# Grouped construction of the weighted fp16 high and low halves through a shared fp32 staging buffer, with the work divided over three engines and the head of the kernel reordered

A Trainium2 kernel in raw Bass, reviewed for correctness before it was run.

## The reference

~~~python
import numpy as np
import jax
import jax.numpy as jnp
def _softmax(x, axis=-1):
    return jax.nn.softmax(x, axis=axis)
def _gelu(x):
    return jax.nn.gelu(x, approximate=True)
def _silu(x):
    return jax.nn.silu(x)
def _sigmoid(x):
    return jax.nn.sigmoid(x)
def _layernorm(x, axis=-1, eps=1e-05):
    m = jnp.mean(x, axis=axis, keepdims=True)
    v = jnp.var(x, axis=axis, keepdims=True)
    return (x - m) / jnp.sqrt(v + eps)
def _scatter_add(tgt, idx, src, axis=0):
    return tgt.at[idx].add(src)
def _segment_sum(src, seg, n):
    return jax.ops.segment_sum(src, seg, n)
kernel_name = 'mk_adj_resnorm_d1_adj_r2_22cf1c'
def setup_inputs(seed: int=0):
    np.random.seed(seed)
    _w = jnp.asarray
    def _rec_inputs():
        import jax
        import jax.numpy as jnp
        _gk = jax.random.key(seed)
        x = -0.0005207 + 1.001 * jax.random.normal(jax.random.fold_in(_gk, 1), (8192, 128), jnp.float32)
        _w = (1.0 + jnp.arange(8192, dtype=jnp.float32)) ** (-0.5)
        _w = _w / _w.mean()
        _pij = jnp.clip(0.00195312 * _w[:, None] * _w[None, :], 0.0, 1.0)
        _a = jax.random.uniform(jax.random.fold_in(_gk, 2), (8192, 8192)) < _pij
        adj = _a.astype(jnp.int32)
        return (x, adj)
    x, adj = _rec_inputs()
    def _L0_gnn_setup():
        import jax, jax.numpy as jnp
        import numpy as np
        N = 4096
        D_IN = 128
        D_OUT = 128
        NEG_INF = -9000000000000000.0
        key = jax.random.key(seed)
        k1, k2, k3, k4 = jax.random.split(key, 4)
        node_features = jax.random.normal(k1, (N, D_IN), dtype=jnp.float32)
        adjacency_matrix = jax.random.randint(k2, (N, N), 0, 2, dtype=jnp.int32)
        W = jax.random.normal(k3, (D_OUT, D_IN), dtype=jnp.float32) / np.sqrt(D_IN)
        b_W = jnp.zeros((D_OUT,), dtype=jnp.float32)
        a_vec = jax.random.normal(k4, (2 * D_OUT,), dtype=jnp.float32) / np.sqrt(2 * D_OUT)
        b_a = jnp.zeros((1,), dtype=jnp.float32)
        return {'node_features': node_features, 'adjacency_matrix': adjacency_matrix, 'W': W, 'b_W': b_W, 'a_vec': a_vec, 'b_a': b_a}
    _L0_gnn_all = _L0_gnn_setup()
    _L0_gnn_in = {k: v for k, v in _L0_gnn_all.items() if k in ('W', 'b_W', 'a_vec', 'b_a')}
    del _L0_gnn_all
    return {'x': x, 'adj': adj, 'L0_gnn_W': _L0_gnn_in['W'], 'L0_gnn_b_W': _L0_gnn_in['b_W'], 'L0_gnn_a_vec': _L0_gnn_in['a_vec'], 'L0_gnn_b_a': _L0_gnn_in['b_a']}
def reference(x, adj, L0_gnn_W, L0_gnn_b_W, L0_gnn_a_vec, L0_gnn_b_a):
    import jax
    import jax.numpy as jnp
    def _L0_gnn_ref(node_features, adjacency_matrix, W, b_W, a_vec, b_a):
        import jax, jax.numpy as jnp
        import numpy as np
        N = 4096
        D_IN = 128
        D_OUT = 128
        NEG_INF = -9000000000000000.0
        h = node_features @ W.T + b_W
        a1, a2 = (a_vec[:D_OUT], a_vec[D_OUT:])
        e = (h @ a1)[:, None] + (h @ a2)[None, :] + b_a[0]
        e = jnp.where(e > 0, e, 0.2 * e)
        scores = jnp.where(adjacency_matrix > 0, e, jnp.float32(NEG_INF))
        attention = jax.nn.softmax(scores, axis=1)
        h_prime = attention @ h
        return h_prime
    x = _layernorm(x + _L0_gnn_ref(x, adj, L0_gnn_W, L0_gnn_b_W, L0_gnn_a_vec, L0_gnn_b_a), axis=-1)
    return x
_drawn_inputs = setup_inputs
def setup_inputs(seed=0):
    import zlib
    import numpy as np
    out = dict(_drawn_inputs(seed))
    spreads = {'L0_gnn_b_W': (0.0, 0.1)}
    factors = {}
    for name, (base, spread) in spreads.items():
        noise = np.random.default_rng([zlib.crc32(name.encode()), seed]).standard_normal(out[name].shape)
        drawn = base * np.exp(spread * noise) if base else spread * noise
        out[name] = jnp.asarray(drawn.astype(out[name].dtype))
    for name, factor in factors.items():
        out[name] = (out[name] * factor).astype(out[name].dtype)
    return out
~~~

## The kernel before

This version passed the check below.

~~~python
import concourse.bass as bass
from concourse import mybir
from concourse.alu_op_type import AluOpType as ALU
from contextlib import ExitStack
P = 128
F32, F16, U8, U32, I8 = (mybir.dt.float32, mybir.dt.float16, mybir.dt.uint8, mybir.dt.uint32, mybir.dt.int8)
I32, F8 = mybir.dt.int32, mybir.dt.float8e4
ACT = mybir.ActivationFunctionType
AX = mybir.AxisListType
RMAX = bass.bass_isa.ReduceOp.max
D = 128
Q = 4
SLOPE = 0.2
EARLY = 14
X_LOADS = 4
HEAD = 12
EPS = 1e-5
EDGE = 0x78
POS, NEG = 0x38, 0x40
NEG_SCALE = 0.5
WORD = 0x01010101
W_TOP = 2.0 ** 15
TINY = 1e-30
POOL_STEPS = 5
TAIL_STEPS = 2
def gat_kernel(nc, x, adj, w_in, b_w, a_vec, b_a, out, s_lin):
    N = x.shape[0]
    QC = N // Q
    NB = QC // P
    KT = NB * 4
    BLOCKS = N // P
    PAIRS = BLOCKS // 2
    SLAB = 2
    SLABS = 2
    SC = SLAB * QC
    SW = SC // 4
    RING = 4
    DA = D + 1
    DS = D + 2
    MV = 2 * DA
    ctx = ExitStack()
    with ctx:
        def sb(name, shape, dt):
            return ctx.enter_context(nc.sbuf_tensor(name, shape, dt))
        def sem(name):
            return ctx.enter_context(nc.semaphore(name))
        adj_ring = sb("adj_ring", [P, RING, SC], I32)
        mask_words = sb("mask_words", [P, KT * P], U32)
        turned = sb("turned", [P, 2, SW], U32)
        w_parts = sb("w_parts", [P, KT, 2, MV], F16)
        s2_row = sb("s2_row", [P, QC], F32)
        edge = sb("edge", [P, 2, SC], U8)
        sign = sb("sign", [P, 2, SC], I8)
        scaled = sb("scaled", [P, 2, MV], F32)
        both = sb("both", [P, 2, MV], F32)
        num = sb("num", [P, 2, D], F32)
        x_blk = sb("x_blk", [P, 2, D], F32)
        y_blk = sb("y_blk", [P, 2, D], F32)
        o_blk = sb("o_blk", [P, 2, D], F32)
        h_mean = sb("h_mean", [P, D], F32)
        den = sb("den", [P, 2, 4], F32)
        rest = sb("rest", [P, 2, D], F32)
        minus_half = sb("minus_half", [P, 1], F32)
        stats = sb("stats", [P, 2, 6], F32)
        mv = sb("mv", [P, 2, 4], F32)
        s1_stripe = sb("s1_stripe", [P, N // 32], F32)
        u_row = sb("u_row", [P, 8, BLOCKS], F32)
        a_col = sb("a_col", [P, 2], F32)
        bw_col = sb("bw_col", [P, 1], F32)
        ba_sb = sb("ba_sb", [1, 1], F32)
        v_col = sb("v_col", [P, 6, KT], F32)
        tops = sb("tops", [P, 20], F32)
        top_all = sb("top_all", [P, 8], F32)
        psum = ctx.enter_context(nc.psum_tensor("psum", [P, 8, 512], F32))
        early = sign[:, :, :].bitcast(F32).rearrange("p u n -> p (u n)")
        sizes = [0, D, DS, DS, DS, 2 * KT, N // P, N // 32, P, P, P]
        starts = [sum(sizes[:n + 1]) for n in range(len(sizes))]
        w_sb, wt, bias_row, bias_all, s_col, s1_lin, s1_rep, s1_blk, ident, ones = (early[:, a:b] for a, b in zip(starts, starts[1:]))
        bias_row, s1_blk = bias_row[0:1], s1_blk[0:BLOCKS]
        s_col = s_col.rearrange("p (w t) -> p w t", w=2)
        s1_lin = s1_lin.rearrange("p (h i) -> p h i", h=2)
        s1_rep = s1_rep.rearrange("p (h q i) -> p h q i", h=2, q=Q)
        masks = mask_words[:, :].rearrange("p (u m b s i) -> p u m b s i", u=2, m=2, b=NB, s=4)
        masks8 = mask_words[:, :].bitcast(F8).rearrange("p (u m n) -> p u m n", u=2, m=2)
        x_all = adj_ring[:, 2:4, :].bitcast(F32).rearrange("p u n -> p (u n)").rearrange("p (b k d) -> p b k d", b=NB, k=4)
        hs = x_all.rearrange("p b k d -> p (b k) d")
        xt = adj_ring[:, 1, :].bitcast(F32).rearrange("p (u n) -> p u n", u=SC // 512)
        edge32 = edge[:, :, :].bitcast(U32)
        sign32 = sign[:, :, :].bitcast(U32)
        acc = lambda u, m: psum[:, 2 * u + m, 0:MV]
        ps_xt = lambda g: psum[:, g % 2, :]
        ps_h = lambda g: psum[:, 2 + 2 * (g % 2):4 + 2 * (g % 2), :].rearrange("p a (b n) -> p (a b) n", b=2)
        ps_small = psum[:, 6, :]
        ps_mean = psum[:, 7, 0:D]
        adj_in = [sem(f"adj_in{r}") for r in range(RING)]
        x_in, wts_in, x_blk_in, out_done = [sem(f"x_in{c}") for c in range(X_LOADS)], sem("wts_in"), [sem(f"x_blk_in{u}") for u in range(2)], [sem(f"out_done{u}") for u in range(2)]
        s_out, s2_row_in, s1_lin_in = sem("s_out"), sem("s2_row_in"), sem("s1_lin_in")
        consts, ident0 = sem("consts"), sem("ident0")
        pool_step, den_done, rest_done, rden_done = sem("pool_step"), sem("den_done"), sem("rest_done"), sem("rden_done")
        wt_ps, wt_sb, bias_ps, bias_sb = sem("wt_ps"), sem("wt_sb"), sem("bias_ps"), sem("bias_sb")
        xt_ps, xt_sb, h_ps, h_sb, s_sb = sem("xt_ps"), sem("xt_sb"), sem("h_ps"), sem("h_sb"), sem("s_sb")
        vchain, top_red, aug_hi, aug_lo, mean_ps, mean_sb = sem("vchain"), sem("top_red"), sem("aug_hi"), sem("aug_lo"), sem("mean_ps"), sem("mean_sb")
        v_arg, v_exp, v_scaled, w_hi, w_lo = sem("v_arg"), sem("v_exp"), sem("v_scaled"), [sem(f"w_hi{m}") for m in range(2)], sem("w_lo")
        s1_spread, s1_ps, s1_set, u_arg, u_exp, u_set = sem("s1_spread"), sem("s1_ps"), sem("s1_set"), sem("u_arg"), sem("u_exp"), sem("u_set")
        edge_done, sign_done, code_done, turn_done, mask_done = sem("edge_done"), sem("sign_done"), sem("code_done"), sem("turn_done"), sem("mask_done")
        acc_done, scaled_done, both_done, num_done, y_done, norm_done = (sem(n) for n in ("acc_done", "scaled_done", "both_done", "num_done", "y_done", "norm_done"))
        h_top, tail = sem("h_top"), sem("tail")
        carried = {e: sem(f"carried_{n}") for n, e in (("pool", nc.gpsimd.engine), ("pe", nc.tensor.engine), ("dve", nc.vector.engine))}
        block = ctx.enter_context(nc.Block())
        x_tiles = x.rearrange("(q b c k) d -> q c b (k d)", q=Q, b=NB, c=32)
        adj_rows = adj.rearrange("(r s i) (q n) -> q i r s n", s=SLAB, i=32, q=Q)
        s_tiles = s_lin.rearrange("w (q b c k) -> w q c b k", q=Q, b=NB, c=32)
        def quad(q):
            return slice(32 * q, 32 * q + 32)
        def at_least(eng, semaphore, value, first):
            if not first or value > 0:
                eng.wait_ge(semaphore, value)
        def carry(eng):
            eng.sem_inc(carried[eng.engine], 1)
        @block.sync
        def _(sp):
            def slab_in(pair, i, first):
                slab = pair * 4 + i
                if not first:
                    sp.wait_ge(edge_done, slab - RING + 1)
                for q in range(Q):
                    sp.dma_start(adj_ring[quad(q), i, :].rearrange("p (s n) -> p s n", s=SLAB),
                                 adj_rows[q, :, bass.ds(slab, 1), :, :].rearrange("i r s n -> i (r s) n")).then_inc(adj_in[i], 16)
            for c in range(X_LOADS):
                part = slice(c * NB // X_LOADS, (c + 1) * NB // X_LOADS)
                for q in range(Q):
                    sp.dma_start(x_all[quad(q), part].rearrange("p b k d -> p b (k d)"), x_tiles[q, :, part]).then_inc(x_in[c], 16)
            slab_in(0, 0, True)
            sp.wait_ge(h_sb, NB)
            sp.wait_ge(s_sb, NB)
            for w in range(2):
                for q in range(Q):
                    sp.dma_start(s_tiles[w, q], s_col[quad(q), w, :].rearrange("p (b k) -> p b k", k=4)).then_inc(s_out, 16)
            sp.wait_ge(s_out, 2 * Q * 16)
            for q in range(Q):
                sp.dma_start(s2_row[quad(q), :], s_lin[1:2, q * QC:(q + 1) * QC].to_broadcast([32, QC])).then_inc(s2_row_in, 16)
            sp.dma_start(s1_lin[:], s_lin[0].rearrange("(h s i) -> s h i", h=2, i=32)).then_inc(s1_lin_in, 16)
            sp.dma_start(s1_blk[:], s_lin[0].rearrange("(n p) -> n p", p=P)).then_inc(s1_lin_in, 16)
            slab_in(0, 1, True)
            for i in range(2):
                sp.wait_ge(w_lo, (i + 1) * KT)
                sp.wait_ge(mean_ps, i + 1)
                slab_in(0, 2 + i, True)
            with sp.Fori(1, PAIRS) as pair:
                for i in range(4):
                    slab_in(pair, i, False)
        @block.gpsimd
        def _(pool):
            nc.gpsimd.memset(ident[:], 0.0).then_inc(ident0, 1)
            nc.gpsimd.memset(ones[:], 1.0).then_inc(consts, 1)
            nc.gpsimd.memset(minus_half[:], -0.5).then_inc(consts, 1)
            pool.wait_ge(ident0, 1)
            nc.gpsimd.affine_select(out=ident[:], in_=ident[:], compare_op=ALU.not_equal, fill=1.0, base=0,
                                    pattern=[[-1, P]], channel_multiplier=1).then_inc(consts, 1)
            pool.wait_ge(vchain, 3)
            nc.gpsimd.partition_all_reduce(top_all[:, 0:3], tops[:, 0:3], P, RMAX).then_inc(top_red, 1)
            pool.wait_ge(v_scaled, 2)
            for t in range(KT):
                nc.gpsimd.tensor_scalar(w_parts[:, t, 1, 0:D], hs[:, t, :], v_col[:, 5, t:t + 1], 1.0,
                                        ALU.mult, ALU.mult).then_inc(w_hi[1], 1)
            pool.wait_ge(mean_sb, 1)
            def sums(pair, u):
                blk = pair * 2 + u
                def step(ins, n):
                    ins.then_inc(pool_step, 1)
                    pool.wait_ge(pool_step, blk * POOL_STEPS + n)
                    carry(pool)
                pool.wait_ge(both_done, blk + 1)
                step(nc.gpsimd.tensor_tensor(den[:, u, 0:1], both[:, u, D:DA], both[:, u, MV - 1:MV], ALU.add), 1)
                nc.gpsimd.tensor_scalar(den[:, u, 1:2], den[:, u, 0:1], TINY, top_all[:, 4:5], ALU.max, ALU.mult).then_inc(den_done, 1)
                step(nc.gpsimd.tensor_scalar(den[:, u, 2:3], den[:, u, 0:1], 0.0, None, ALU.is_equal), 2)
                nc.gpsimd.tensor_tensor(num[:, u, :], both[:, u, 0:D], both[:, u, DA:MV - 1], ALU.add).then_inc(num_done, 1)
                step(nc.gpsimd.tensor_scalar(rest[:, u, :], h_mean[:], den[:, u, 2:3], 1.0, ALU.mult, ALU.mult), 3)
                pool.wait_ge(x_blk_in[u], (pair + 1) * 16)
                nc.gpsimd.tensor_tensor(rest[:, u, :], rest[:, u, :], x_blk[:, u, :], ALU.add).then_inc(rest_done, 1)
            def norm(pair, u):
                blk = pair * 2 + u
                def step(ins, n):
                    ins.then_inc(pool_step, 1)
                    pool.wait_ge(pool_step, blk * POOL_STEPS + n)
                    carry(pool)
                pool.wait_ge(y_done, blk + 2)
                carry(pool)
                step(nc.gpsimd.tensor_scalar(mv[:, u, 2:3], mv[:, u, 1:2], EPS, 1.0, ALU.add, ALU.mult), 4)
                step(nc.gpsimd.tensor_tensor(mv[:, u, 3:4], mv[:, u, 2:3], minus_half[:], ALU.pow), 5)
                nc.gpsimd.tensor_scalar(o_blk[:, u, :], y_blk[:, u, :], mv[:, u, 0:1], mv[:, u, 3:4],
                                        ALU.subtract, ALU.mult).then_inc(norm_done, 1)
            def store(pair, u):
                blk = pair * 2 + u
                pool.wait_ge(norm_done, blk + 1)
                pool.dma_start(out[bass.ds(blk * P, P), :], o_blk[:, u, :]).then_inc(out_done[u], 16)
            def both_blocks(pair, first):
                for u in range(2):
                    sums(pair, u)
                    if not first:
                        pool.wait_ge(out_done[u], pair * 16)
                    norm(pair, u)
                    store(pair, u)
            both_blocks(0, True)
            with pool.Fori(1, PAIRS) as pair:
                both_blocks(pair, False)
            for u in range(2):
                pool.wait_ge(out_done[u], PAIRS * 16)
        @block.scalar
        def _(act):
            act.dma_start(w_sb[:], w_in).then_inc(wts_in, 16)
            act.dma_start(a_col[:], a_vec.rearrange("(c o) -> o c", c=2), allow_slow_non_contiguous=True).then_inc(wts_in, 16)
            act.dma_start(bw_col[:], b_w.rearrange("(o c) -> o c", c=1), allow_slow_non_contiguous=True).then_inc(wts_in, 16)
            act.dma_start(bias_row[0:1, 0:D], b_w.rearrange("(c o) -> c o", c=1)).then_inc(wts_in, 16)
            act.dma_start(ba_sb[:], b_a.rearrange("(c o) -> c o", c=1)).then_inc(wts_in, 16)
            for g in range(NB):
                act.wait_ge(xt_ps, g + 1)
                if g >= 2:
                    act.wait_ge(h_ps, g - 1)
                nc.scalar.copy(xt[:, g % 2, :], ps_xt(g)).then_inc(xt_sb, 1)
            act.wait_ge(v_arg, 1)
            nc.scalar.activation(v_col[:, 2, :], v_col[:, 0, :], ACT.Exp).then_inc(v_exp, 1)
            nc.scalar.activation(v_col[:, 3, :], v_col[:, 0, :], ACT.Exp, scale=SLOPE).then_inc(v_exp, 1)
            def high(tiles):
                for t in tiles:
                    nc.scalar.mul(w_parts[:, t, 0, 0:D], hs[:, t, :], v_col[:, 4, t:t + 1]).then_inc(w_hi[0], 1)
            act.wait_ge(v_scaled, 2)
            high(range(0, HEAD))
            act.wait_ge(s2_row_in, Q * 16)
            act.wait_ge(s1_set, 1)
            def signs(blk, u, sl, first):
                slab = blk * SLABS + sl
                at_least(act, code_done, slab - 1, first)
                for s in range(SLAB):
                    col = slab * SLAB + s
                    nc.scalar.activation(sign[:, sl, s * QC:(s + 1) * QC], s2_row[:], ACT.Sign,
                                         bias=s1_stripe[:, bass.ds(col, 1)]).then_inc(sign_done, 1)
            def rows_of_block():
                act.wait_ge(mean_ps, 2)
                nc.scalar.mul(h_mean[:], ps_mean, 1.0 / N).then_inc(mean_sb, 1)
                act.wait_ge(u_arg, 1)
                nc.scalar.activation(u_row[:, 4:6, :], u_row[:, 2:4, :], ACT.Exp).then_inc(u_exp, 1)
            def scale(blk, u):
                act.wait_ge(acc_done, blk + 1)
                nc.scalar.mul(scaled[:, u, :], acc(u, 0), u_row[:, 4, bass.ds(blk, 1)]).then_inc(scaled_done, 1)
            def load_x(blk, u, first):
                if not first:
                    act.wait_ge(y_done, blk)
                act.dma_start(x_blk[:, u, :], x[bass.ds(blk * P, P), :]).then_inc(x_blk_in[u], 16)
            def iteration(pair):
                for u in range(2):
                    blk = pair * 2 + u
                    signs(blk, u, 0, False)
                    signs(blk, u, 1, False)
                    scale(blk - 2, u)
                    load_x(blk - 1, 1 - u, False)
            for u in range(2):
                signs(u, u, 0, True)
                signs(u, u, 1, True)
                if u == 0:
                    high(range(HEAD, KT))
                    rows_of_block()
                else:
                    load_x(0, 0, True)
            with act.Fori(1, PAIRS) as pair:
                iteration(pair)
            load_x(BLOCKS - 1, 1, False)
            for u in range(2):
                scale(BLOCKS - 2 + u, u)
        @block.tensor
        def _(pe):
            pe.wait_ge(consts, 3)
            pe.wait_ge(wts_in, 5 * 16)
            nc.tensor.transpose(ps_small[:, 0:D], w_sb[:], ident[:]).then_inc(wt_ps, 1)
            nc.tensor.matmul(ps_mean[:, 0:2], w_sb[:], a_col[:], start=True, stop=True).then_inc(wt_ps, 1)
            nc.tensor.matmul(ps_mean[0:1, 64:66], bw_col[:], a_col[:], start=True, stop=True).then_inc(wt_ps, 1)
            pe.wait_ge(bias_sb, 1)
            pe.wait_ge(wt_sb, 3)
            nc.tensor.matmul(ps_small[:, 256:256 + DS], ones[0:1, :], bias_row[:], start=True, stop=True).then_inc(bias_ps, 1)
            def turn_x(g):
                if g % (NB // X_LOADS) == 0:
                    pe.wait_ge(x_in[g // (NB // X_LOADS)], Q * 16)
                if g >= 2:
                    pe.wait_ge(xt_sb, g - 1)
                for k in range(4):
                    last = nc.tensor.transpose(ps_xt(g)[:, k * P:(k + 1) * P], x_all[:, g, k, :], ident[:])
                last.then_inc(xt_ps, 1)
            turn_x(0)
            for g in range(NB):
                if g + 1 < NB:
                    turn_x(g + 1)
                pe.wait_ge(xt_sb, g + 1)
                if g >= 2:
                    pe.wait_ge(h_sb, g - 1)
                for k in range(4):
                    last = nc.tensor.matmul(ps_h(g)[:, k, 0:DS], xt[:, g % 2, k * P:(k + 1) * P], wt[:], start=True, stop=True)
                last.then_inc(h_ps, 1)
            pe.wait_ge(h_sb, NB)
            for t in range(KT):
                last = nc.tensor.matmul(ps_mean, ones[:], hs[:, t, :], start=(t == 0), stop=(t == KT - 1))
                if t % (KT // 2) == KT // 2 - 1:
                    last.then_inc(mean_ps, 1)
            pe.wait_ge(s1_spread, 1)
            for half in range(2):
                last = nc.tensor.transpose(ps_small[:, half * P:(half + 1) * P],
                                           s1_rep[:, half].rearrange("s q i -> s (q i)"), ident[:])
            nc.tensor.transpose(ps_small[:, 2 * P:2 * P + BLOCKS], s1_blk[:], ident[0:BLOCKS, 0:BLOCKS]).then_inc(s1_ps, 1)
            def block_sums(pair, u, first):
                blk = pair * 2 + u
                if not first:
                    pe.wait_ge(both_done, blk - 1)
                pe.wait_ge(mask_done, 2 * SLABS * (blk + 1))
                if not first:
                    carry(pe)
                for t in range(KT):
                    b, k = divmod(t, 4)
                    if first and u == 0:
                        pe.wait_ge(w_lo, 2 * t + 2)
                    for m in range(2):
                        o = b * 4 * P + k
                        last = nc.tensor.matmul(acc(u, m), masks8[:, u, m, o:o + 4 * (P - 1) + 1:4], w_parts[:, t, m, :],
                                                start=(t == 0), stop=(t == KT - 1))
                last.then_inc(acc_done, 1)
            for u in range(2):
                block_sums(0, u, True)
            with pe.Fori(1, PAIRS) as pair:
                for u in range(2):
                    block_sums(pair, u, False)
        @block.vector
        def _(dve):
            def edges(pair, u, sl):
                slot = u * SLABS + sl
                dve.wait_ge(adj_in[slot], (pair + 1) * Q * 16)
                nc.vector.tensor_scalar(edge[:, sl, :], adj_ring[:, slot, :], 0.0, float(EDGE), ALU.is_gt, ALU.mult).then_inc(edge_done, 1)
            dve.wait_ge(wt_ps, 3)
            nc.vector.tensor_copy(wt[:, 0:D], ps_small[:, 0:D]).then_inc(wt_sb, 1)
            nc.vector.tensor_copy(wt[:, D:DS], ps_mean[:, 0:2]).then_inc(wt_sb, 1)
            nc.vector.tensor_scalar(bias_row[0:1, D:D + 1], ps_mean[0:1, 64:65], ba_sb[0:1, 0:1], None, ALU.add).then_inc(bias_sb, 1)
            nc.vector.tensor_copy(bias_row[0:1, D + 1:DS], ps_mean[0:1, 65:66]).then_inc(wt_sb, 1)
            dve.wait_ge(bias_ps, 1)
            nc.vector.tensor_copy(bias_all[:], ps_small[:, 256:256 + DS]).then_inc(bias_sb, 1)
            dve.wait_ge(bias_sb, 2)
            for g in range(NB):
                if g == EARLY:
                    edges(0, 0, 0)
                dve.wait_ge(h_ps, g + 1)
                nc.vector.tensor_tensor(s_col[:, :, 4 * g:4 * g + 4].rearrange("p w t -> p t w"), ps_h(g)[:, :, D:DS],
                                        bias_all[:, D:DS].rearrange("p (a d) -> p a d", a=1).to_broadcast([P, 4, 2]), ALU.add).then_inc(s_sb, 1)
                nc.vector.tensor_tensor(hs[:, 4 * g:4 * g + 4, :], ps_h(g)[:, :, 0:D],
                                        bias_all[:, 0:D].rearrange("p (a d) -> p a d", a=1).to_broadcast([P, 4, D]), ALU.add).then_inc(h_sb, 1)
                if g >= 1:
                    dve.wait_ge(h_sb, g)
                    nc.vector.tensor_reduce(tops[:, 4 + g - 1:4 + g], hs[:, 4 * g - 4:4 * g, :], AX.XY, ALU.max,
                                            apply_absolute_value=True).then_inc(h_top, 1)
            dve.wait_ge(h_sb, NB)
            nc.vector.tensor_reduce(tops[:, 4 + NB - 1:4 + NB], hs[:, KT - 4:KT, :], AX.XY, ALU.max,
                                    apply_absolute_value=True).then_inc(h_top, 1)
            dve.wait_ge(s_sb, NB)
            nc.vector.tensor_reduce(tops[:, 0:1], s_col[:, 1, :], AX.X, ALU.max).then_inc(vchain, 1)
            nc.vector.tensor_reduce(tops[:, 1:2], s_col[:, 1, :], AX.X, ALU.min, negate=True).then_inc(vchain, 1)
            dve.wait_ge(h_top, NB)
            nc.vector.tensor_reduce(tops[:, 2:3], tops[:, 4:4 + NB], AX.X, ALU.max).then_inc(vchain, 1)
            dve.wait_ge(top_red, 1)
            nc.vector.tensor_scalar(v_col[:, 0, :], s_col[:, 1, :], top_all[:, 0:1], None, ALU.subtract).then_inc(v_arg, 1)
            nc.vector.tensor_scalar(top_all[:, 3:4], top_all[:, 2:3], TINY, None, ALU.max).then_inc(vchain, 1)
            dve.wait_ge(vchain, 4)
            nc.vector.reciprocal(top_all[:, 4:5], top_all[:, 3:4]).then_inc(vchain, 1)
            dve.wait_ge(vchain, 5)
            dve.wait_ge(v_exp, 2)
            for m in range(2):
                nc.vector.tensor_scalar(v_col[:, 4 + m, :], v_col[:, 2 + m, :], top_all[:, 4:5], W_TOP, ALU.mult, ALU.mult).then_inc(v_scaled, 1)
            for m in range(2):
                nc.vector.tensor_scalar(w_parts[:, :, m, D], v_col[:, 2 + m, :], W_TOP, None, ALU.mult).then_inc(aug_hi, 1)
            dve.wait_ge(aug_hi, 2)
            for m in range(2):
                nc.vector.scalar_tensor_tensor(w_parts[:, :, m, MV - 1], v_col[:, 2 + m, :], W_TOP, w_parts[:, :, m, D],
                                               ALU.mult, ALU.subtract).then_inc(aug_lo, 1)
            dve.wait_ge(s1_lin_in, 32)
            nc.vector.tensor_copy(s1_rep[:], s1_lin[:].rearrange("p h (a i) -> p h a i", a=1).to_broadcast([P, 2, Q, 32])).then_inc(s1_spread, 1)
            dve.wait_ge(v_scaled, 2)
            def low(tiles):
                for t in tiles:
                    for m in range(2):
                        dve.wait_ge(w_hi[m], t + 1)
                        nc.vector.scalar_tensor_tensor(w_parts[:, t, m, DA:MV - 1], hs[:, t, :], v_col[:, 4 + m, t:t + 1],
                                                       w_parts[:, t, m, 0:D], ALU.mult, ALU.subtract).then_inc(w_lo, 1)
            def row_factors():
                nc.vector.tensor_scalar(u_row[:, 0, :], ps_small[:, 2 * P:2 * P + BLOCKS], top_all[:, 0:1], None, ALU.add).then_inc(vchain, 1)
                dve.wait_ge(vchain, 6)
                nc.vector.scalar_tensor_tensor(u_row[:, 1, :], u_row[:, 0, :], SLOPE, u_row[:, 0, :], ALU.mult, ALU.max).then_inc(vchain, 1)
                dve.wait_ge(vchain, 7)
                nc.vector.tensor_tensor(u_row[:, 2, :], u_row[:, 0, :], u_row[:, 1, :], ALU.subtract).then_inc(vchain, 1)
                nc.vector.scalar_tensor_tensor(u_row[:, 3, :], u_row[:, 0, :], SLOPE, u_row[:, 1, :], ALU.mult, ALU.subtract).then_inc(vchain, 1)
                dve.wait_ge(vchain, 9)
                nc.vector.engine_nop().then_inc(u_arg, 1)
            def codes(pair, u, sl):
                slab = (pair * 2 + u) * SLABS + sl
                dve.wait_ge(sign_done, SLAB * (slab + 1))
                dve.wait_ge(edge_done, slab + 1)
                nc.vector.scalar_tensor_tensor(edge32[:, sl, :], sign32[:, sl, :], POS * WORD, edge32[:, sl, :],
                                               ALU.bitwise_xor, ALU.bitwise_and).then_inc(code_done, 1)
            def turns(pair, u, sl):
                slab = (pair * 2 + u) * SLABS + sl
                dve.wait_ge(code_done, slab + 1)
                nc.vector.transpose(turned[:, sl, :], edge32[:, sl, :]).then_inc(turn_done, 1)
            def split(pair, u, sl, m):
                slab = (pair * 2 + u) * SLABS + sl
                if m == 0:
                    dve.wait_ge(turn_done, slab + 1)
                src = turned[:, sl, :].rearrange("p (s b i) -> p b s i", s=SLAB, b=NB)
                nc.vector.tensor_scalar(masks[:, u, m, :, sl * SLAB:(sl + 1) * SLAB, :], src, (POS, NEG)[m] * WORD, None,
                                        ALU.bitwise_and).then_inc(mask_done, 1)
            def combine(blk, u):
                dve.wait_ge(scaled_done, blk + 1)
                nc.vector.scalar_tensor_tensor(both[:, u, :], acc(u, 1), u_row[:, 6, bass.ds(blk, 1)], scaled[:, u, :],
                                               ALU.mult, ALU.add).then_inc(both_done, 1)
            def over_den(blk, u):
                dve.wait_ge(den_done, blk + 1)
                nc.vector.reciprocal(den[:, u, 3:4], den[:, u, 1:2]).then_inc(rden_done, 1)
            def add_up(blk, u):
                dve.wait_ge(num_done, blk + 1)
                dve.wait_ge(rest_done, blk + 1)
                dve.wait_ge(rden_done, blk + 1)
                nc.vector.scalar_tensor_tensor(y_blk[:, u, :], num[:, u, :], den[:, u, 3:4], rest[:, u, :], ALU.mult, ALU.add).then_inc(tail, 1)
            def moments(blk, u):
                dve.wait_ge(tail, blk * TAIL_STEPS + 1)
                nc.vector.bn_stats(stats[:, u, :], y_blk[:, u, :]).then_inc(tail, 1)
                dve.wait_ge(tail, blk * TAIL_STEPS + 2)
                carry(dve)
                nc.vector.bn_aggr(mv[:, u, 0:2], stats[:, u, :]).then_inc(y_done, 1)
            def block_codes(pair, u):
                for stage in (edges, codes, turns):
                    for sl in range(SLABS):
                        stage(pair, u, sl)
            dve.wait_ge(s1_ps, 1)
            nc.vector.tensor_copy(s1_stripe[:], ps_small[:, 0:2 * P]).then_inc(s1_set, 1)
            row_factors()
            low(range(0, HEAD))
            edges(0, 0, 1)
            for stage in (codes, turns):
                for sl in range(SLABS):
                    stage(0, 0, sl)
            for sl in range(SLABS):
                for m in range(2):
                    split(0, 0, sl, m)
            low(range(HEAD, KT))
            dve.wait_ge(u_exp, 1)
            nc.vector.tensor_scalar(u_row[:, 6, :], u_row[:, 5, :], NEG_SCALE, None, ALU.mult).then_inc(u_set, 1)
            nc.vector.engine_nop().then_inc(y_done, 1)
            dve.wait_ge(u_set, 1)
            dve.wait_ge(mean_sb, 1)
            block_codes(0, 1)
            for sl in range(SLABS):
                for m in range(2):
                    split(0, 1, sl, m)
            with dve.Fori(1, PAIRS) as pair:
                for u in range(2):
                    before = pair * 2 + u - 2
                    block_codes(pair, u)
                    combine(before, u)
                    split(pair, u, 0, 0)
                    split(pair, u, 0, 1)
                    split(pair, u, 1, 0)
                    over_den(before, u)
                    split(pair, u, 1, 1)
                    add_up(before, u)
                    moments(before, u)
            for u in range(2):
                before = BLOCKS - 2 + u
                combine(before, u)
                over_den(before, u)
                add_up(before, u)
                moments(before, u)
_INS = ["x", "adj", "L0_gnn_W", "L0_gnn_b_W", "L0_gnn_a_vec", "L0_gnn_b_a"]
def kernel(**inputs):
    import numpy as _np
    import concourse.bacc as _bacc
    from concourse import mybir as _mybir
    from concourse.bass_utils import run_bass_kernel_spmd as _run
    nc = _bacc.Bacc("TRN2", target_bir_lowering=False, num_devices=1)
    arrays, args = {}, []
    for name in _INS:
        a = _np.ascontiguousarray(inputs[name])
        arrays[f"in_{name}"] = a
        args.append(nc.dram_tensor(f"in_{name}", a.shape, _mybir.dt.from_np(a.dtype), kind="ExternalInput").ap())
    n, d = inputs["x"].shape
    out = nc.dram_tensor("out_0", (n, d), _mybir.dt.float32, kind="ExternalOutput").ap()
    s_lin = nc.dram_tensor("s_lin", (2, n), _mybir.dt.float32, kind="Internal").ap()
    gat_kernel(nc, *args, out, s_lin)
    r = _run(nc, [arrays], core_ids=[0])
    return r.results[0]["out_0"]
~~~

## The change

The weights `exp(s2) * h` are now built eight tiles at a time. ScalarE and GpSimd write fp32 products into `wide`, a two-slot staging buffer laid over the not yet used second half of `mask_words`. The high fp16 half is then one large copy per group, and the low half one large subtract on VectorE, which replaces 128 small instructions. GpSimd takes the last `TAIL` groups of the first weight as well, so that ScalarE is free sooner. The second half of the mean matmuls moves behind the `s1` transposes, and `ones` gets its own tensor because it now outlives the overlaid `early` region.

~~~diff
--- before.py
+++ after.py
@@ -12,9 +12,11 @@
 Q = 4
 SLOPE = 0.2
 EARLY = 14
 X_LOADS = 4
-HEAD = 12
+GROUP = 8
+HEAD = 2
+TAIL = 2
 EPS = 1e-5
 EDGE = 0x78
 POS, NEG = 0x38, 0x40
 NEG_SCALE = 0.5
@@ -67,23 +69,25 @@
         u_row = sb("u_row", [P, 8, BLOCKS], F32)
         a_col = sb("a_col", [P, 2], F32)
         bw_col = sb("bw_col", [P, 1], F32)
         ba_sb = sb("ba_sb", [1, 1], F32)
+        ones = sb("ones", [P, P], F32)
         v_col = sb("v_col", [P, 6, KT], F32)
         tops = sb("tops", [P, 20], F32)
         top_all = sb("top_all", [P, 8], F32)
         psum = ctx.enter_context(nc.psum_tensor("psum", [P, 8, 512], F32))
         early = sign[:, :, :].bitcast(F32).rearrange("p u n -> p (u n)")
-        sizes = [0, D, DS, DS, DS, 2 * KT, N // P, N // 32, P, P, P]
+        sizes = [0, D, DS, DS, DS, 2 * KT, N // P, N // 32, P, P]
         starts = [sum(sizes[:n + 1]) for n in range(len(sizes))]
-        w_sb, wt, bias_row, bias_all, s_col, s1_lin, s1_rep, s1_blk, ident, ones = (early[:, a:b] for a, b in zip(starts, starts[1:]))
+        w_sb, wt, bias_row, bias_all, s_col, s1_lin, s1_rep, s1_blk, ident = (early[:, a:b] for a, b in zip(starts, starts[1:]))
         bias_row, s1_blk = bias_row[0:1], s1_blk[0:BLOCKS]
         s_col = s_col.rearrange("p (w t) -> p w t", w=2)
         s1_lin = s1_lin.rearrange("p (h i) -> p h i", h=2)
         s1_rep = s1_rep.rearrange("p (h q i) -> p h q i", h=2, q=Q)
         masks = mask_words[:, :].rearrange("p (u m b s i) -> p u m b s i", u=2, m=2, b=NB, s=4)
         masks8 = mask_words[:, :].bitcast(F8).rearrange("p (u m n) -> p u m n", u=2, m=2)
         x_all = adj_ring[:, 2:4, :].bitcast(F32).rearrange("p u n -> p (u n)").rearrange("p (b k d) -> p b k d", b=NB, k=4)
+        wide = mask_words[:, KT * P // 2:].bitcast(F32).rearrange("p (m u t d) -> p m u t d", m=2, u=2, d=D)
         hs = x_all.rearrange("p b k d -> p (b k) d")
         xt = adj_ring[:, 1, :].bitcast(F32).rearrange("p (u n) -> p u n", u=SC // 512)
         edge32 = edge[:, :, :].bitcast(U32)
         sign32 = sign[:, :, :].bitcast(U32)
@@ -99,9 +103,9 @@
         pool_step, den_done, rest_done, rden_done = sem("pool_step"), sem("den_done"), sem("rest_done"), sem("rden_done")
         wt_ps, wt_sb, bias_ps, bias_sb = sem("wt_ps"), sem("wt_sb"), sem("bias_ps"), sem("bias_sb")
         xt_ps, xt_sb, h_ps, h_sb, s_sb = sem("xt_ps"), sem("xt_sb"), sem("h_ps"), sem("h_sb"), sem("s_sb")
         vchain, top_red, aug_hi, aug_lo, mean_ps, mean_sb = sem("vchain"), sem("top_red"), sem("aug_hi"), sem("aug_lo"), sem("mean_ps"), sem("mean_sb")
-        v_arg, v_exp, v_scaled, w_hi, w_lo = sem("v_arg"), sem("v_exp"), sem("v_scaled"), [sem(f"w_hi{m}") for m in range(2)], sem("w_lo")
+        v_arg, v_exp, v_scaled, wide_done, w_hi, w_lo = sem("v_arg"), sem("v_exp"), sem("v_scaled"), [sem(f"wide_done{m}") for m in range(2)], [sem(f"w_hi{m}") for m in range(2)], sem("w_lo")
         s1_spread, s1_ps, s1_set, u_arg, u_exp, u_set = sem("s1_spread"), sem("s1_ps"), sem("s1_set"), sem("u_arg"), sem("u_exp"), sem("u_set")
         edge_done, sign_done, code_done, turn_done, mask_done = sem("edge_done"), sem("sign_done"), sem("code_done"), sem("turn_done"), sem("mask_done")
         acc_done, scaled_done, both_done, num_done, y_done, norm_done = (sem(n) for n in ("acc_done", "scaled_done", "both_done", "num_done", "y_done", "norm_done"))
         h_top, tail = sem("h_top"), sem("tail")
@@ -111,8 +115,11 @@
         adj_rows = adj.rearrange("(r s i) (q n) -> q i r s n", s=SLAB, i=32, q=Q)
         s_tiles = s_lin.rearrange("w (q b c k) -> w q c b k", q=Q, b=NB, c=32)
         def quad(q):
             return slice(32 * q, 32 * q + 32)
+        groups = KT // GROUP
+        def part(g, m, lo):
+            return w_parts[:, g * GROUP:(g + 1) * GROUP, m, lo * DA:lo * DA + D]
         def at_least(eng, semaphore, value, first):
             if not first or value > 0:
                 eng.wait_ge(semaphore, value)
         def carry(eng):
@@ -142,9 +149,9 @@
             sp.dma_start(s1_lin[:], s_lin[0].rearrange("(h s i) -> s h i", h=2, i=32)).then_inc(s1_lin_in, 16)
             sp.dma_start(s1_blk[:], s_lin[0].rearrange("(n p) -> n p", p=P)).then_inc(s1_lin_in, 16)
             slab_in(0, 1, True)
             for i in range(2):
-                sp.wait_ge(w_lo, (i + 1) * KT)
+                sp.wait_ge(w_lo, (i + 1) * groups)
                 sp.wait_ge(mean_ps, i + 1)
                 slab_in(0, 2 + i, True)
             with sp.Fori(1, PAIRS) as pair:
                 for i in range(4):
@@ -159,11 +166,16 @@
                                     pattern=[[-1, P]], channel_multiplier=1).then_inc(consts, 1)
             pool.wait_ge(vchain, 3)
             nc.gpsimd.partition_all_reduce(top_all[:, 0:3], tops[:, 0:3], P, RMAX).then_inc(top_red, 1)
             pool.wait_ge(v_scaled, 2)
-            for t in range(KT):
-                nc.gpsimd.tensor_scalar(w_parts[:, t, 1, 0:D], hs[:, t, :], v_col[:, 5, t:t + 1], 1.0,
-                                        ALU.mult, ALU.mult).then_inc(w_hi[1], 1)
+            for g in range(groups):
+                for m in ((1, 0) if g >= groups - TAIL else (1,)):
+                    if g >= 2:
+                        pool.wait_ge(w_lo, 2 * (g - 1))
+                    for t in range(GROUP):
+                        last = nc.gpsimd.tensor_scalar(wide[:, m, g % 2, t, :], hs[:, g * GROUP + t, :],
+                                                       v_col[:, 4 + m, g * GROUP + t:g * GROUP + t + 1], 1.0, ALU.mult, ALU.mult)
+                    last.then_inc(wide_done[m], 1)
             pool.wait_ge(mean_sb, 1)
             def sums(pair, u):
                 blk = pair * 2 + u
                 def step(ins, n):
@@ -220,11 +232,18 @@
                 nc.scalar.copy(xt[:, g % 2, :], ps_xt(g)).then_inc(xt_sb, 1)
             act.wait_ge(v_arg, 1)
             nc.scalar.activation(v_col[:, 2, :], v_col[:, 0, :], ACT.Exp).then_inc(v_exp, 1)
             nc.scalar.activation(v_col[:, 3, :], v_col[:, 0, :], ACT.Exp, scale=SLOPE).then_inc(v_exp, 1)
-            def high(tiles):
-                for t in tiles:
-                    nc.scalar.mul(w_parts[:, t, 0, 0:D], hs[:, t, :], v_col[:, 4, t:t + 1]).then_inc(w_hi[0], 1)
+            def high(some):
+                for g in some:
+                    if g >= 2:
+                        act.wait_ge(w_lo, 2 * (g - 1))
+                    for t in range(GROUP):
+                        last = nc.scalar.mul(wide[:, 0, g % 2, t, :], hs[:, g * GROUP + t, :],
+                                             v_col[:, 4, g * GROUP + t:g * GROUP + t + 1])
+                    last.then_inc(wide_done[0], 1)
+                    act.wait_ge(wide_done[0], g + 1)
+                    nc.scalar.copy(part(g, 0, 0), wide[:, 0, g % 2]).then_inc(w_hi[0], 1)
             act.wait_ge(v_scaled, 2)
             high(range(0, HEAD))
             act.wait_ge(s2_row_in, Q * 16)
             act.wait_ge(s1_set, 1)
@@ -257,9 +276,9 @@
             for u in range(2):
                 signs(u, u, 0, True)
                 signs(u, u, 1, True)
                 if u == 0:
-                    high(range(HEAD, KT))
+                    high(range(HEAD, groups - TAIL))
                     rows_of_block()
                 else:
                     load_x(0, 0, True)
             with act.Fori(1, PAIRS) as pair:
@@ -295,17 +314,19 @@
                 for k in range(4):
                     last = nc.tensor.matmul(ps_h(g)[:, k, 0:DS], xt[:, g % 2, k * P:(k + 1) * P], wt[:], start=True, stop=True)
                 last.then_inc(h_ps, 1)
             pe.wait_ge(h_sb, NB)
-            for t in range(KT):
-                last = nc.tensor.matmul(ps_mean, ones[:], hs[:, t, :], start=(t == 0), stop=(t == KT - 1))
-                if t % (KT // 2) == KT // 2 - 1:
-                    last.then_inc(mean_ps, 1)
+            def mean_half(half):
+                for t in range(half * KT // 2, (half + 1) * KT // 2):
+                    last = nc.tensor.matmul(ps_mean, ones[:], hs[:, t, :], start=(t == 0), stop=(t == KT - 1))
+                last.then_inc(mean_ps, 1)
+            mean_half(0)
             pe.wait_ge(s1_spread, 1)
             for half in range(2):
                 last = nc.tensor.transpose(ps_small[:, half * P:(half + 1) * P],
                                            s1_rep[:, half].rearrange("s q i -> s (q i)"), ident[:])
             nc.tensor.transpose(ps_small[:, 2 * P:2 * P + BLOCKS], s1_blk[:], ident[0:BLOCKS, 0:BLOCKS]).then_inc(s1_ps, 1)
+            mean_half(1)
             def block_sums(pair, u, first):
                 blk = pair * 2 + u
                 if not first:
                     pe.wait_ge(both_done, blk - 1)
@@ -313,10 +334,10 @@
                 if not first:
                     carry(pe)
                 for t in range(KT):
                     b, k = divmod(t, 4)
-                    if first and u == 0:
-                        pe.wait_ge(w_lo, 2 * t + 2)
+                    if first and u == 0 and t % GROUP == 0:
+                        pe.wait_ge(w_lo, 2 * (t // GROUP + 1))
                     for m in range(2):
                         o = b * 4 * P + k
                         last = nc.tensor.matmul(acc(u, m), masks8[:, u, m, o:o + 4 * (P - 1) + 1:4], w_parts[:, t, m, :],
                                                 start=(t == 0), stop=(t == KT - 1))
@@ -377,14 +398,17 @@
                                                ALU.mult, ALU.subtract).then_inc(aug_lo, 1)
             dve.wait_ge(s1_lin_in, 32)
             nc.vector.tensor_copy(s1_rep[:], s1_lin[:].rearrange("p h (a i) -> p h a i", a=1).to_broadcast([P, 2, Q, 32])).then_inc(s1_spread, 1)
             dve.wait_ge(v_scaled, 2)
-            def low(tiles):
-                for t in tiles:
-                    for m in range(2):
-                        dve.wait_ge(w_hi[m], t + 1)
-                        nc.vector.scalar_tensor_tensor(w_parts[:, t, m, DA:MV - 1], hs[:, t, :], v_col[:, 4 + m, t:t + 1],
-                                                       w_parts[:, t, m, 0:D], ALU.mult, ALU.subtract).then_inc(w_lo, 1)
+            def low(some):
+                for g in some:
+                    for m in (1, 0):
+                        if m == 1 or g >= groups - TAIL:
+                            dve.wait_ge(wide_done[m], g + 1)
+                            nc.vector.tensor_copy(part(g, m, 0), wide[:, m, g % 2]).then_inc(w_hi[m], 1)
+                    for m in (1, 0):
+                        dve.wait_ge(w_hi[m], g + 1)
+                        nc.vector.tensor_tensor(part(g, m, 1), wide[:, m, g % 2], part(g, m, 0), ALU.subtract).then_inc(w_lo, 1)
             def row_factors():
                 nc.vector.tensor_scalar(u_row[:, 0, :], ps_small[:, 2 * P:2 * P + BLOCKS], top_all[:, 0:1], None, ALU.add).then_inc(vchain, 1)
                 dve.wait_ge(vchain, 6)
                 nc.vector.scalar_tensor_tensor(u_row[:, 1, :], u_row[:, 0, :], SLOPE, u_row[:, 0, :], ALU.mult, ALU.max).then_inc(vchain, 1)
@@ -431,20 +455,20 @@
             def block_codes(pair, u):
                 for stage in (edges, codes, turns):
                     for sl in range(SLABS):
                         stage(pair, u, sl)
+            low(range(0, HEAD))
             dve.wait_ge(s1_ps, 1)
             nc.vector.tensor_copy(s1_stripe[:], ps_small[:, 0:2 * P]).then_inc(s1_set, 1)
             row_factors()
-            low(range(0, HEAD))
             edges(0, 0, 1)
             for stage in (codes, turns):
                 for sl in range(SLABS):
                     stage(0, 0, sl)
             for sl in range(SLABS):
                 for m in range(2):
                     split(0, 0, sl, m)
-            low(range(HEAD, KT))
+            low(range(HEAD, groups))
             dve.wait_ge(u_exp, 1)
             nc.vector.tensor_scalar(u_row[:, 6, :], u_row[:, 5, :], NEG_SCALE, None, ALU.mult).then_inc(u_set, 1)
             nc.vector.engine_nop().then_inc(y_done, 1)
             dve.wait_ge(u_set, 1)
~~~

## The check

The check is the build for the chip, then a run in the instruction-level simulator with its race detector on. The run must end, and the outputs must be finite and agree with the reference within bounds. The ways it can end:

A. it passes
B. a data race: two accesses to the same memory (SBUF, PSUM or DRAM) that nothing orders, a PSUM bank conflict among them
C. a semaphore race: a wait that different increments can meet, or an increment or clear that is not ordered with a wait and can change what the wait sees
D. deadlock or hang: instructions wait on each other for ever, whether the build finds the cycle, the simulator stops, or the run times out
E. NaN or inf turns up in an output or on the way
F. wrong values: finite, but they differ from the reference by more than the check allows
G. a read of memory that was never written or still holds another tile's data, or an access out of bounds
H. the build refuses the kernel: no space, an operand or instruction that the hardware rules do not allow, or a check of the builder such as low-precision accumulation
I. the chip stops the program with an error

## The review, before the run

With N = 8192: KT = 64, `groups` = 8, `HEAD` = 2, `TAIL` = 2.

**Space and views.**
- By my sum the SBUF tensors come to 212,244 bytes per partition, about 212,416 with 32-byte padding. That is under about 208 KiB, so it is tight but fits.
- `wide` covers 4096 words = 2·2·8·128, so t = `GROUP`.
- `sizes` now gives nine slices for nine names.
- `part(g, m, 1)` is columns 129:257, the same as the old `DA:MV - 1`.
- The local `part` slice in the sync block shadows the helper only there.

**`wide` against `masks`.** `wide` is exactly the u = 1 half. `split(0, 1, ...)` first writes it after `low(range(HEAD, groups))` on the same engine. By then VectorE has waited on `w_hi[0]` and on both `wide_done` semaphores. Safe, since the later `dve.wait_ge(u_set, 1)` also covers VectorE's own subtracts that read `wide`.

**Slot reuse.** Slot g % 2 is rewritten only after `w_lo >= 2 * (g - 1)`, meaning groups 0 to g-2 are fully subtracted. Safe for the bytes.

**`hs` against the adjacency loads.** `w_lo >= 8` covers tiles 0–31 and 16 covers the rest. `mean_ps` 1 and 2 cover the PE reads. Safe.

**`early` under `sign`.** ScalarE writes `sign` after `s1_set`, which follows `s1_ps`. The later `mean_half(1)` reads only `ones` and `hs`, and `ones` has moved out. Safe.

**PSUM.** The mean group stays open in bank 7 while the transposes write bank 6. VectorE reads bank 6 after `s1_ps`. No bank is shared.

**PE weights.** The wait `2 * (t // GROUP + 1)` matches two `w_lo` increments per group. The extra columns D and MV-1 precede `w_lo` in VectorE order, as before.

**Progress.** `low(0)` and `low(1)` need only GpSimd groups 0–1 and ScalarE groups 0–1, and neither waits for later VectorE work. `high(2..5)` needs `w_lo` 2 to 8, and GpSimd groups 6 and 7 need 10 and 12. No cycle.

**Numerics.** hi = fp16(wide) and lo = fp16(wide - hi), the same split as before.

**Semaphores with more than one incrementing engine.**
- `w_hi[0]` gets six increments from ScalarE and two from VectorE. VectorE waits for 6 in `low(5)` before its own copy in `low(6)`, so these are ordered.
- `wide_done[1]` is GpSimd only.
- `wide_done[0]` gets increments 1 to 6 from ScalarE (g = 0..5) and two from GpSimd (g = 6, 7).

The last one is the least trustworthy place. GpSimd's group 6 with m = 0 is held only by `pool.wait_ge(w_lo, 2 * (g - 1))`, which is 10, so groups 0 to 4 are finished. `low(4)` needs `w_hi[0] >= 5`, which is ScalarE's copy of group 4. It says nothing about ScalarE's group 5, which starts at `w_lo >= 8` and may still be multiplying.

GpSimd's `last.then_inc(wide_done[m], 1)` for g = 6 is therefore concurrent with ScalarE's increment for g = 5.

ScalarE then executes `act.wait_ge(wide_done[0], g + 1)`, which is 6. That value can be ScalarE 0..5, as intended, or ScalarE 0..4 plus GpSimd's group 6. In the second case `nc.scalar.copy(part(g, 0, 0), wide[:, 0, g % 2])` is released before its own products in slot 1 are known to be finished.

By likely timing GpSimd arrives later, since it does sixteen operations first. No wait enforces that. GpSimd's group 7 is safe, because `w_lo >= 12` follows group 5. Only the wait for 6 is ambiguous.

The old code had one incrementing engine per `w_hi[m]`. The new tail breaks that discipline for `wide_done[0]`. A checker that asks which increments can satisfy a wait should reject it.

Chances: A 12%, B 5%, C 76%, D 1%, E 1%, F 1%, G 1%, H 3%, I 0%.

Forecast: C

## The result

The version failed with a semaphore race.

~~~text
SemaphoreRace: Pool (I-291) increments semaphore 140:wide_done0 from 6 to 7 and is not ordered after Activation (I-598)'s wait for it >= 6, which can be met by Activation (I-596) (incremented it to 6) and also by this update: on hardware the wait may pass after either.
~~~

## The repair

A later version passed the same check. Against the failing version:

~~~diff
--- before.py
+++ after.py
@@ -104,7 +104,7 @@
         wt_ps, wt_sb, bias_ps, bias_sb = sem("wt_ps"), sem("wt_sb"), sem("bias_ps"), sem("bias_sb")
         xt_ps, xt_sb, h_ps, h_sb, s_sb = sem("xt_ps"), sem("xt_sb"), sem("h_ps"), sem("h_sb"), sem("s_sb")
         vchain, top_red, aug_hi, aug_lo, mean_ps, mean_sb = sem("vchain"), sem("top_red"), sem("aug_hi"), sem("aug_lo"), sem("mean_ps"), sem("mean_sb")
-        v_arg, v_exp, v_scaled, wide_done, w_hi, w_lo = sem("v_arg"), sem("v_exp"), sem("v_scaled"), [sem(f"wide_done{m}") for m in range(2)], [sem(f"w_hi{m}") for m in range(2)], sem("w_lo")
+        v_arg, v_exp, v_scaled, wide_done, w_hi, w_lo = sem("v_arg"), sem("v_exp"), sem("v_scaled"), [sem(f"wide_done{m}") for m in range(3)], [sem(f"w_hi{m}") for m in range(2)], sem("w_lo")
         s1_spread, s1_ps, s1_set, u_arg, u_exp, u_set = sem("s1_spread"), sem("s1_ps"), sem("s1_set"), sem("u_arg"), sem("u_exp"), sem("u_set")
         edge_done, sign_done, code_done, turn_done, mask_done = sem("edge_done"), sem("sign_done"), sem("code_done"), sem("turn_done"), sem("mask_done")
         acc_done, scaled_done, both_done, num_done, y_done, norm_done = (sem(n) for n in ("acc_done", "scaled_done", "both_done", "num_done", "y_done", "norm_done"))
@@ -174,7 +174,7 @@
                     for t in range(GROUP):
                         last = nc.gpsimd.tensor_scalar(wide[:, m, g % 2, t, :], hs[:, g * GROUP + t, :],
                                                        v_col[:, 4 + m, g * GROUP + t:g * GROUP + t + 1], 1.0, ALU.mult, ALU.mult)
-                    last.then_inc(wide_done[m], 1)
+                    last.then_inc(wide_done[m or 2], 1)
             pool.wait_ge(mean_sb, 1)
             def sums(pair, u):
                 blk = pair * 2 + u
@@ -396,14 +396,15 @@
             for m in range(2):
                 nc.vector.scalar_tensor_tensor(w_parts[:, :, m, MV - 1], v_col[:, 2 + m, :], W_TOP, w_parts[:, :, m, D],
                                                ALU.mult, ALU.subtract).then_inc(aug_lo, 1)
-            dve.wait_ge(s1_lin_in, 32)
-            nc.vector.tensor_copy(s1_rep[:], s1_lin[:].rearrange("p h (a i) -> p h a i", a=1).to_broadcast([P, 2, Q, 32])).then_inc(s1_spread, 1)
             dve.wait_ge(v_scaled, 2)
             def low(some):
                 for g in some:
                     for m in (1, 0):
                         if m == 1 or g >= groups - TAIL:
-                            dve.wait_ge(wide_done[m], g + 1)
+                            if m == 1:
+                                dve.wait_ge(wide_done[1], g + 1)
+                            else:
+                                dve.wait_ge(wide_done[2], g + 1 - (groups - TAIL))
                             nc.vector.tensor_copy(part(g, m, 0), wide[:, m, g % 2]).then_inc(w_hi[m], 1)
                     for m in (1, 0):
                         dve.wait_ge(w_hi[m], g + 1)
@@ -456,7 +457,10 @@
                 for stage in (edges, codes, turns):
                     for sl in range(SLABS):
                         stage(pair, u, sl)
-            low(range(0, HEAD))
+            low(range(0, HEAD - 1))
+            dve.wait_ge(s1_lin_in, 32)
+            nc.vector.tensor_copy(s1_rep[:], s1_lin[:].rearrange("p h (a i) -> p h a i", a=1).to_broadcast([P, 2, Q, 32])).then_inc(s1_spread, 1)
+            low(range(HEAD - 1, HEAD))
             dve.wait_ge(s1_ps, 1)
             nc.vector.tensor_copy(s1_stripe[:], ps_small[:, 0:2 * P]).then_inc(s1_set, 1)
             row_factors()
~~~

## Which parts matter

Each of these was run through the same check:

- only the part of the repair at lines 177 to 177 (from `last.then_inc(wide_done[m], 1)`) of the failing version: was refused by the build ("IndexError: list index out of range /   line 513, in kernel: gat_kernel(nc, *args, out, s_lin) /   line 159, in gat_kernel: @block.gpsimd")
- only the part of the repair at lines 399 to 400 (from `dve.wait_ge(s1_lin_in, 32)`) of the failing version: deadlocked ("DeadlockException: Deadlock detected! / simulate(): machine quiescent with 73 timeline(s) still parked — deadlock: /   core 0 I-1660: parked on SemWait { wait: SyncWait { sync_type: semaphore, id: 146, ant_name: Some("s1_ps"), wait_mode: sem_ge_imm, wait_value: Some(1), wait_reg: None }, receive_overhead_ns: 7 }")
- only the part of the repair at lines 406 to 406 (from `dve.wait_ge(wide_done[m], g + 1)`) of the failing version: was refused by the build ("IndexError: list index out of range /   line 516, in kernel: gat_kernel(nc, *args, out, s_lin) /   line 350, in gat_kernel: @block.vector")
- only the part of the repair at lines 459 to 459 (from `low(range(0, HEAD))`) of the failing version: failed with a data race ("RaceCondition: Single-core race (core 0) / WRITE(sign) without proper synchronization with prior op READ(sign) which is PE instruction #165, but this WRITE is only synchronized with PE instructions through #132. / Prior Instruction I-953 :  PE Matmult wait:S[s1_spread]>=1 out=[dt.float32@psum_set+3072:[[4096, 128], [1, 128]]] in=[dt.float32@sign_set+1094:[[2048, 128], [1, 128]], dt.float32@sign_set+710:[[2048, 128], [1, 128]]] start_tensor_calc=True stop_tensor_calc=True is_transpose=True tile_size=(128, 128) tile_position=(0, 0) ")
- the repair without its part at lines 107 to 107 (from `v_arg, v_exp, v_scaled, wide_done, w_hi, w_lo = sem("v_arg"), sem("v_e`) of the failing version: was refused by the build ("IndexError: list index out of range /   line 517, in kernel: gat_kernel(nc, *args, out, s_lin) /   line 159, in gat_kernel: @block.gpsimd")
- the repair without its part at lines 399 to 400 (from `dve.wait_ge(s1_lin_in, 32)`) of the failing version: failed with a data race ("RaceCondition: Single-core race (core 0) / WRITE(sign) without proper synchronization with prior op READ(sign) which is PE instruction #165, but this WRITE is only synchronized with PE instructions through #132. / Prior Instruction I-953 :  PE Matmult wait:S[s1_spread]>=1 out=[dt.float32@psum_set+3072:[[4096, 128], [1, 128]]] in=[dt.float32@sign_set+1094:[[2048, 128], [1, 128]], dt.float32@sign_set+710:[[2048, 128], [1, 128]]] start_tensor_calc=True stop_tensor_calc=True is_transpose=True tile_size=(128, 128) tile_position=(0, 0) ")

## Why

**The fault.** `wide_done[0]` is incremented by two engines, and nothing orders GpSimd's group 6 increment after ScalarE's wait for 6.

ScalarE increments it once per group in `high`. The calls are `high(range(0, HEAD))` and `high(range(HEAD, groups - TAIL))`. With `groups` = 8, `HEAD` = 2 and `TAIL` = 2 that is groups 0 to 5, or six increments. After each one it executes `act.wait_ge(wide_done[0], g + 1)`. Only group 5 waits for 6.

GpSimd increments the same semaphore through `last.then_inc(wide_done[m], 1)` with m = 0, for groups 6 and 7. In group 6 that increment is held back only by `pool.wait_ge(w_lo, 2 * (g - 1))`, a wait for 10. `low` gives two `w_lo` increments per group, so 10 means that groups 0 to 4 are finished. For group 4 VectorE has waited for `w_hi[0]` at 5, which is ScalarE's copy of group 4. Nothing in that chain covers ScalarE's group 5 products or its wait for 6.

So two sets of increments can reach 6. One is ScalarE's own six. The other is ScalarE's first five plus GpSimd's group 6. In the simulated run the order was the intended one: I-596 brought the count to 6, and Pool's I-291 took it from 6 to 7. The checker objects because that last increment is "not ordered after" the wait in I-598.

**What cures it.** Three parts belong together:
- `wide_done` becomes three semaphores instead of two.
- GpSimd signals `wide_done[m or 2]`, so its m = 0 work goes to index 2 and its m = 1 work stays on index 1.
- VectorE waits for `wide_done[2]` with `g + 1 - (groups - TAIL)`, which is 1 and 2 for groups 6 and 7.

`wide_done[0]` then has ScalarE as its only incrementer, and each later count implies the earlier ones. The ambiguity is removed, not hidden.

Line 177 alone, line 406 alone, and the repair without line 107 were each refused with "IndexError: list index out of range". These show only that index 2 needs the longer list.

**What has nothing to do with it.** Lines 399 to 400 and line 459 move the `s1_rep` copy to a point after `low(range(0, HEAD - 1))`. Neither touches `wide_done`.
- Only 399 to 400 removes the copy that increments `s1_spread`. In code order PE's `pe.wait_ge(s1_spread, 1)` stands before the transpose that increments `s1_ps`, so PE waits for ever, and the tool reports a timeline parked on `s1_ps`.
- Only 459 leaves two copies. PE may start its transposes after the first, while the second rewrites `s1_rep`, which lies under `sign`. The operand offset 710 in the message is the start of `s1_rep` by `sizes`: 128 + 3·130 + 128 + 64. That the unnamed WRITE is the second copy is an inference.
- The repair without 399 to 400 has the same two copies and gives the same message.

So these two parts are two halves of one move and must be applied together.

**Not settled.** The three semaphore parts without the move were not run, nor was the move without them. The code says that the former should be enough to remove this message.

## On a chip

It could do harm on a chip, though only if GpSimd's group 6 signal arrived before ScalarE's own sixth, which the work ahead of it makes unlikely but no wait forbids. ScalarE's copy of group 5 could then read slot 1 before its own products had landed; the Trainium skill's "VectorE: DVE Perf Modes" page reports measured stale same-engine reads with no semaphore between two operations, a ScalarE accumulator output used as the next operation's `scale` operand among them. That the values could go wrong here rests on the code and that page; nothing was run on a chip.

## The review in hindsight

The forecast and the cause were both right. The deciding step was to list, for each semaphore with more than one incrementing engine, which increments can reach each awaited value. "It says nothing about ScalarE's group 5" separates what `w_lo` at 10 proves from what the wait for 6 needs, and the two sets that the review lists are the ambiguity that the tool names.

The review also cleared `w_hi[0]`, which two engines increment as well, because VectorE waits for 6 before its own copy in `low(6)`. The repaired version keeps that sharing and passes, which agrees. Its remark that GpSimd probably arrives later was rightly given no weight; the simulated run did go in the intended order and was still refused.

## What to carry to other kernels

When a change moves the tail of a loop to another engine, list the incrementing engines of every semaphore that the loop signals. For each wait, ask whether a different set of increments could reach its value. For a second incrementer, check that each of its increments is ordered after every wait that it could otherwise help to meet, as with `w_hi[0]` here, and check the later waits too if the first engine goes on incrementing. Where that order is missing, a semaphore of its own, with the counts of its waits worked out afresh, is the repair used here. A guard that protects the reuse of a buffer slot does not by itself order the semaphore increments.
